# A change to a kernel

A Trainium2 kernel in raw Bass. Each change is traced through the code before it is run; then its result is given, and at the end why.

## The kernel

This version passes the check below. Parts that the changes do not touch are left out, as marked.

~~~python
from contextlib import ExitStack
import numpy as np
import concourse.bass as bass
from concourse import mybir
# ... lines 5 to 11 stand in the diff
ACT = mybir.ActivationFunctionType
AX = mybir.AxisListType.X
P = 128
HEADS, DH = 8, 16
# ... lines 16 to 23 stand in the diff
    T = B * N
    E, _, HID = w1.shape
    NT = T // P
    TPB = N // P
    HC = HID // P
    CAP = int(CAP_FACTOR * T / E)
    CHUNKS = [(c * P, min(P, CAP - c * P)) for c in range(-(-CAP // P))]
    NC = len(CHUNKS)
    LAST, HALF = NC - 1, P // 2
    assert CHUNKS[LAST][1] <= HALF and E % 2 == 0
    TE = NT * E
    ROW = C + 2 * E
    SPILL = (2 + E) * T
    MAJ = 32
    SUB = P // MAJ
# ... lines 39 to 47 stand in the diff
    QUARTERS = [(q * NT // 4, (q + 1) * NT // 4) for q in range(4)]
    X_PARTS = [(0, 1), (1, 2), (2, B // 2), (B // 2, B)]
    def part_of(b):
        return next(n for n, (_, end) in enumerate(X_PARTS) if b < end)
    assert C == P and TE == P and HEADS * DH == C
    x_d = x.rearrange("b l w c -> (b l w) c").rearrange("(t p) c -> p t c", p=P)
    out_rows = out.rearrange("b l w c -> (b l w) c")
    out_d = out_rows.rearrange("(t p) c -> p t c", p=P)
    table = nc.dram_tensor("table", [T, ROW], F32, kind="Internal").ap()
    table_d = table.rearrange("(t p) c -> p t c", p=P)
    parts = nc.dram_tensor("parts", [SPILL + (E // 2 + 1) * P, C], F32, kind="Internal").ap()
    parts_d = parts[0:2 * T, :].rearrange("(k t p) c -> p k t c", k=2, p=P)
    parts_flat = parts[0:2 * T, :].rearrange("(p t) c -> p (t c)", p=P)
    with ExitStack() as ctx:
        def sb(name, shape, dt=F32):
            return ctx.enter_context(nc.sbuf_tensor(name, shape, dt))
        def sem(name):
            return ctx.enter_context(nc.semaphore(name))
# ... lines 66 to 71 left out
        b2_sb = sb("b2_sb", [P, E, C])
        w1_sb = sb("w1_sb", [C, E, HID])
        w2_sb = sb("w2_sb", [P, E, HC, C])
        ident = sb("ident", [P, P])
        ones = sb("ones", [P, P])
        head_mask = sb("head_mask", [P, P])
        sqrt_first = sb("sqrt_first", [P, 1])
        head_mean = sb("head_mean", [P, P])
        upto = sb("upto", [P, P], BF16)
        warm_rhs = sb("warm_rhs", [P, 512], BF16)
# ... lines 82 to 88 stand in the diff
        token16 = sb("token16", [P, NT], F16)
        iota_maj = sb("iota_maj", [P, MAJ, NT], U16)
        iota_cm = sb("iota_cm", [P, CM, NT], U16)
# ... lines 92 to 98 stand in the diff
        eps = sb("eps", [P, 2])
        zero1 = sb("zero1", [P, 1])
        col_mean = sb("col_mean", [P, P])
        w_h = sb("w_h", [C, 3 * C])
        w_c = sb("w_c", [C, 3 * C])
        w_sum = sb("w_sum", [C, 2 * HEADS])
        q_rows = sb("q_rows", [1, 2, HEADS, DH])
        q_cols = sb("q_cols", [P, 2])
        kbeta_rows = sb("kbeta_rows", [P, HEADS, DH])
# ... lines 108 to 112 left out
        xT = sb("xT", [C, T])
        q_work = sb("q_work", [P, 2, T])
# ... lines 115 to 130 left out
        rows = sb("rows", [P, NT, ROW])
# ... lines 132 to 140 left out
        prob = sb("prob", [P, NT, E])
        g1 = sb("g1", [P, NT, E])
        g2 = sb("g2", [P, NT, E])
        g3 = sb("g3", [P, NT, E])
        g4 = sb("g4", [P, NT, E])
        s1 = sb("s1", [P, NT])
        s2 = sb("s2", [P, NT])
        s3 = sb("s3", [P, NT])
        s4 = sb("s4", [P, NT])
        s5 = sb("s5", [P, NT])
        choice = sb("choice", [P, NT, E])
# ... lines 152 to 166 stand in the diff
        fits = sb("fits", [P, E, NT])
        first_rows = sb("first_rows", [P, 1], U32)
        first_gather = w_h[:, 0:ROW]
        pos = sb("pos", [P, E, NT])
        slot = sb("slot", [P, E, NT], U16)
        maj = sb("maj", [P, E, NT], U16)
        cm = sb("cm", [P, E, NT], U16)
        oh_maj = sb("oh_maj", [P, E, MAJ, NT], F16)
        oh_cm = sb("oh_cm", [P, E, CM, NT], F16)
        oh_tok = sb("oh_tok", [P, E, CM, NT], F16)
        grid = [sb(f"grid{g}", [P, SUB, e1 - e0, NC], F16) for g, (e0, e1) in enumerate(GROUPS)]
# ... lines 178 to 182 left out
        xgT = sb("xgT", [C, 2, CAP])
        hid = sb("hid", [P, 2, HC, CAP])
# ... lines 185 to 192 left out
        banks = [ctx.enter_context(nc.psum_tensor(f"bank{i}", [P, 512], F32)) for i in range(8)]
        ps_T, ps_q, ps_kv, ps_d, ps_o, ps_T1, ps_qss, misc = banks
# ... lines 195 to 203 left out
        ps_cnt = banks[7]
        x_in = [sem(f"x_in{n}") for n in range(len(X_PARTS))]
        wqkv_in, vecs_in, gate_in, b_in, w1_in, w2_in = (sem(n) for n in (
            "wqkv_in", "vecs_in", "gate_in", "b_in", "w1_in", "w2_in"))
        pool_step, dve_step = sem("pool_step"), sem("dve_step")
        ident_ready, const_ready, warm_ready = sem("ident_ready"), sem("const_ready"), sem("warm_ready")
        wh_ready, wv_ready, wmean_done, wc_ready, vec_ready, gatec_ready = (
            sem("wh_ready"), sem("wv_ready"), sem("wmean_done"), sem("wc_ready"), sem("vec_ready"), sem("gatec_ready"))
        rows_ready = sem("rows_ready")
        cols_T, cols_ready, eps_ready = sem("cols_T"), sem("cols_ready"), sem("eps_ready")
        gate_T, b1T_done = sem("gate_T"), sem("b1T_done")
        var_ready, std_ready, rstd_ready = sem("var_ready"), sem("std_ready"), sem("rstd_ready")
        T_done, T_copied = sem("T_done"), sem("T_copied")
        q_done, q_copied, kv_done, kv_copied = sem("q_done"), sem("q_copied"), sem("kv_done"), sem("kv_copied")
        qss_done, kqvar_ready, kqstd_ready, kqrstd_ready, kn_ready = (
            sem("qss_done"), sem("kqvar_ready"), sem("kqstd_ready"), sem("kqrstd_ready"), sem("kn_ready"))
        d_done, dots_ready, o_done, o_used, x1_ready = (
            sem("d_done"), sem("dots_ready"), sem("o_done"), sem("o_used"), sem("x1_ready"))
        var2_ready, std2_ready, shift2_ready, x2_ready = (
            sem("var2_ready"), sem("std2_ready"), sem("shift2_ready"), sem("x2_ready"))
        T1_done, T1_copied, logit_done = sem("T1_done"), sem("T1_copied"), sem("logit_done")
        shifted_ready, exp_ready, routed_ready = sem("shifted_ready"), sem("exp_ready"), sem("routed_ready")
        compared, summed, member_ready, run_done = (
            sem("compared"), sem("summed"), sem("member_ready"), sem("run_done"))
        onehot_ready, grid_done, grid_ready, index_done, index_ready = (
            sem("onehot_ready"), sem("grid_done"), sem("grid_ready"), sem("index_done"), sem("index_ready"))
        pair_gathered = [sem(f"pair_gathered{g}") for g in range(E // 2)]
# ... lines 231 to 237 stand in the diff
        second_in = [sem(f"second_in{q}") for q in range(4)]
        summed_out, out_done = sem("summed_out"), sem("out_done")
        block = ctx.enter_context(nc.Block())
        def img(b):
            return slice(b * TPB, (b + 1) * TPB)
        def cols(b):
            return slice(b * N, (b + 1) * N)
        def xg_chunk(e, c):
            if c < LAST:
# ... lines 247 to 254 left out
        def index_at(e, c):
            e0, _ = group_of(e)
# ... lines 257 to 264 left out
        def _(sp):
            for n, (b0, b1_) in enumerate(X_PARTS):
# ... lines 267 to 270 left out
                if n == 1:
                    for k, v in enumerate((q_gamma, q_beta, k_gamma, k_beta)):
# ... lines 273 to 282 left out
            for n in range(4):
                sp.dma_start(parts_flat[:, n * 8 * C:(n + 1) * 8 * C], zeros[:, :]).then_inc(cleared, 16)
            sp.wait_ge(x2_ready, NT)
            sp.wait_ge(routed_ready, 2)
            sp.dma_start(table_d, rows[:, :, :]).then_inc(table_out, 16)
            sp.wait_ge(table_out, 16)
            sp.wait_ge(cleared, 64)
            sp.wait_ge(put_early, 16 * EARLY_PUTS)
            for q, (t0, t1) in enumerate(QUARTERS):
                sp.dma_start(first_part[:, t0:t1, :], parts_d[:, 0, t0:t1, :]).then_inc(first_in[q], 16)
            sp.wait_ge(put_last, 16 * NC)
            for q, (t0, t1) in enumerate(QUARTERS):
                sp.dma_start(second_part[:, t0:t1, :], parts_d[:, 1, t0:t1, :]).then_inc(second_in[q], 16)
            for q, (t0, t1) in enumerate(QUARTERS):
                sp.wait_ge(summed_out, q + 1)
                sp.dma_start(out_d[:, t0:t1, :], x1[:, t0:t1, :]).then_inc(out_done, 16)
            sp.wait_ge(out_done, 64)
        @block.gpsimd
        def _(pool):
            steps = [0]
            def link(ins):
                steps[0] += 1
                ins.then_inc(pool_step, 1)
                pool.wait_ge(pool_step, steps[0])
# ... lines 307 to 309 left out
            link(pool.memset(ident[:, :], 0.0))
            pool.affine_select(out=ident[:, :], in_=ident[:, :], compare_op=ALU.not_equal, fill=1.0,
                               base=0, pattern=[[-1, P]], channel_multiplier=1).then_inc(ident_ready, 1)
            pool.memset(col_mean[:, :], 1.0 / C)
            link(pool.memset(ones[:, :], 1.0))
            hm = head_mask[:, :].rearrange("p (h d) -> p h d", d=DH)
            link(pool.affine_select(out=hm, in_=ones[:, :].rearrange("p (h d) -> p h d", d=DH),
                                    compare_op=ALU.is_ge, fill=0.0, base=0,
                                    pattern=[[-DH, HEADS], [0, DH]], channel_multiplier=1))
# ... lines 319 to 342 stand in the diff
                pool.affine_select(out=own_block[:, :], in_=own_block[:, :], compare_op=ALU.is_ge, fill=0.0, base=MAJ - 1,
# ... lines 344 to 354 stand in the diff
                pool.wait_ge(kv_copied, 4 * b + 2)
                pool.wait_ge(kqrstd_ready, b + 1)
                link(pool.tensor_tensor(by_head(kn[:, img(b), :]), by_head(kv[:, img(b), 0:C]),
                                        kq_rstd[:, img(b), 0, :].unsqueeze(3).broadcast_to([P, TPB, HEADS, DH]), ALU.mult))
                pool.tensor_tensor(by_head(kn[:, img(b), :]), by_head(kn[:, img(b), :]),
                                   vecs[:, 2, :].unsqueeze(1).unsqueeze(1).broadcast_to([P, TPB, HEADS, DH]),
                                   ALU.mult).then_inc(kn_ready, 1)
            def residual(b):
                pool.wait_ge(o_used, b + 1)
                pool.tensor_tensor(x1[:, img(b), :], att[:, img(b), :], xb[:, img(b), :], ALU.add).then_inc(x1_ready, 1)
            pool.memset(zeros[:, :], 0.0).then_inc(zeros_ready, 1)
            pool.memset(y_tail[:, :, :], 0.0)
            pool.iota(tail_rows[:, :], [[P, TAILS]], base=SPILL, channel_multiplier=1)
            pool.iota(third_up[:, :], [[T, E]], base=3 * T, channel_multiplier=0, allow_small_or_imprecise_dtypes=True)
            pool.iota(spill_id[:, :, :], [[P, NT], [T, E]], base=2 * T, channel_multiplier=1,
                      allow_small_or_imprecise_dtypes=True)
            pool.wait_ge(vecs_in, 64)
            pool.tensor_copy(kbeta_rows[:, :, :],
                             vecs[:, 3, :].unsqueeze(1).broadcast_to([P, HEADS, DH])).then_inc(vec_ready, 1)
            for s in range(STEPS):
                if live(s - 3):
# ... lines 376 to 382 stand in the diff
                    pool.indirect_dma_start(
                        out=xg_chunk(e, c), out_offset=None, in_=table,
                        in_offset=bass.IndirectOffsetOnAxis(ap=index[:, index_at(e, c):index_at(e, c) + 1], axis=0)).then_inc(gathered[e], 16)
                else:
                    pool.indirect_dma_start(
# ... lines 388 to 401 stand in the diff
                    pool.wait_ge(cleared, 64)
                for c in range(LAST):
                    at = e % 2 * LAST + c
                    pool.wait_ge(y_ready, NC * e + c + 1)
                    pool.indirect_dma_start(
                        out=parts, out_offset=bass.IndirectOffsetOnAxis(
                            ap=xg_rows[:, e // 2, at, C + E + e:C + E + e + 1], axis=0),
                        in_=y[:, e, c, :], in_offset=None).then_inc(done, 16)
                if e % 2 == 1 or e == E - 2:
                    tail, _ = tail_of(e)
# ... lines 412 to 416 left out
            pool.wait_ge(table_out, 16)
            pool.indirect_dma_start(out=first_gather, out_offset=None, in_=table,
                                    in_offset=bass.IndirectOffsetOnAxis(ap=first_rows[:, 0:1], axis=0)
# ... lines 420 to 424 left out
            assert sum(GATHERS_AFTER) == len(order)
# ... lines 426 to 434 left out
        def _(act):
            def copy_xT(b):
                act.wait_ge(T_done, b + 1)
                act.activation(xT[:, cols(b)], ps_T[:, 0:N], ACT.Copy).then_inc(T_copied, 1)
# ... lines 439 to 444 left out
            act.activation(w_h[:, 2 * C:3 * C], wqkv[:, 2 * C:3 * C], ACT.Copy).then_inc(wv_ready, 1)
# ... lines 446 to 448 left out
            act.activation(q_rows[:, :, :, :], vecs[0:1, 0:2, :].unsqueeze(2).broadcast_to([1, 2, HEADS, DH]),
                           ACT.Copy).then_inc(rows_ready, 1)
            act.wait_ge(cols_T, 1)
            act.activation(q_cols[:, :], ps_small[:, 0:2], ACT.Copy).then_inc(cols_ready, 1)
            act.wait_ge(cols_ready, 1)
            for s in range(STEPS):
# ... lines 455 to 458 left out
                if live(s):
                    act.wait_ge(q_done, s + 1)
                    act.activation(qsqT[:, cols(s)], ps_q[:, 0:N], ACT.Square).then_inc(q_copied, 1)
                    act.activation(qT[:, cols(s)], ps_q[:, 0:N], ACT.Copy, scale=q_cols[:, 0:1]).then_inc(q_copied, 1)
# ... lines 463 to 466 left out
                if live(s):
                    src = ps_kv[:, :].rearrange("p (t c) -> p t c", t=TPB)
                    act.wait_ge(kv_done, s + 1)
                    act.activation(ksq[:, img(s), :], src[:, :, 0:C], ACT.Square).then_inc(kv_copied, 1)
                    act.activation(kv[:, img(s), 0:C], src[:, :, 0:C], ACT.Copy).then_inc(kv_copied, 1)
                    act.wait_ge(rstd_ready, s + 1)
                    for i in range(TPB):
                        t = s * TPB + i
                        act.activation(kv[:, t, C:2 * C], src[:, i, C:2 * C], ACT.Copy,
                                       scale=rstd[:, t:t + 1]).then_inc(kv_copied, 1)
                if live(s - 4):
                    act.wait_ge(T1_done, s - 3)
                    act.activation(x1T[:, cols(s - 4)], ps_T1[:, 0:N], ACT.Copy).then_inc(T1_copied, 1)
            act.wait_ge(var2_ready, 1)
            act.activation(std2[:, :], mv2[:, :, 1], ACT.Sqrt, bias=eps[:, 1:2]).then_inc(std2_ready, 1)
            act.wait_ge(shifted_ready, 1)
            act.activation(expd[:, :, :], shifted[:, :, :], ACT.Exp).then_inc(exp_ready, 1)
            act.wait_ge(shift2_ready, 1)
            for t in range(NT):
                act.activation(rows[:, t, 0:C], x1[:, t, :], ACT.Identity, bias=shift2[:, t:t + 1],
                               scale=rstd2[:, t:t + 1]).then_inc(x2_ready, 1)
# ... lines 488 to 493 stand in the diff
                if e == 1:
                    tokens_in(1)
                for c in range(HC):
                    act.wait_ge(h_done, HC * e + c + 1)
                    if e >= 2 and c == 0:
                        act.wait_ge(y_done, NC * (e - 1))
                    act.activation(hid[:, e % 2, c, :], ps_h[c][:, 0:CAP], ACT.Gelu,
                                   bias=b1T[:, e * HC + c:e * HC + c + 1]).then_inc(h_ready, 1)
        @block.vector
        def _(dve):
            steps = [0]
            def link(ins):
                steps[0] += 1
                ins.then_inc(dve_step, 1)
                dve.wait_ge(dve_step, steps[0])
# ... lines 509 to 516 left out
            def stats_rest(b):
                dve.wait_ge(var_ready, b + 1)
                dve.tensor_scalar(eps_var[:, img(b)], mv[:, img(b), 1], LN_C_EPS, LN_H_EPS, ALU.add, ALU.mult)
# ... lines 520 to 524 left out
            link(dve.tensor_reduce(w_sum[:, :], wv, AX, ALU.add))
            dve.scalar_tensor_tensor(w_h[:, 0:2 * C].rearrange("p (h d) -> p h d", d=DH),
                                     w_sum[:, :].unsqueeze(2).broadcast_to([C, 2 * HEADS, DH]), -1.0 / DH, wv,
                                     ALU.mult, ALU.add).then_inc(wh_ready, 1)
# ... lines 529 to 532 left out
            dve.tensor_tensor(w_c[:, :], w_h[:, :], ps_T1[:, 0:3 * C], ALU.subtract).then_inc(wc_ready, 1)
# ... lines 534 to 536 left out
            for s in range(STEPS):
                if live(s - 1):
                    b = s - 1
                    token_part = eps_var[:, img(b)].unsqueeze(2).broadcast_to([P, TPB, HEADS])
                    dve.wait_ge(kv_copied, 4 * b + 1)
                    link(dve.tensor_reduce(kss[:, img(b), :], ksq[:, img(b), :].rearrange("p t (h d) -> p t h d", d=DH),
                                           AX, ALU.add))
                    dve.scalar_tensor_tensor(kq_var[:, img(b), 0, :], kss[:, img(b), :], 1.0 / DH, token_part,
                                             ALU.mult, ALU.add)
                    dve.wait_ge(qss_done, b + 1)
                    dve.scalar_tensor_tensor(kq_var[:, img(b), 1, :],
                                             ps_qss[:, 0:TPB * HEADS].rearrange("p (t h) -> p t h", h=HEADS), 1.0 / DH,
                                             token_part, ALU.mult, ALU.add).then_inc(kqvar_ready, 1)
                if s == 1:
                    dve.wait_ge(gate_in, 32)
                    link(dve.tensor_reduce(gate_sum[:, :], gate_rows[:, :], AX, ALU.add))
                    dve.scalar_tensor_tensor(gate_c[:, :], gate_sum[:, :].broadcast_to([E, C]), -1.0 / C, gate_rows[:, :],
                                             ALU.mult, ALU.add).then_inc(gatec_ready, 1)
# ... lines 555 to 557 left out
                if live(s - 3):
# ... lines 559 to 561 left out
                    dve.tensor_tensor(att[:, img(b), :].rearrange("p t (h d) -> p t h d", d=DH),
                                      ps_o[:, 0:TPB * P].rearrange("p (t h d) -> p t h d", h=HEADS, d=DH),
                                      kq_rstd[:, img(b), 1, :].unsqueeze(3).broadcast_to([P, TPB, HEADS, DH]), ALU.mult)
                    dve.tensor_tensor(xb[:, img(b), :], x_sb[:, img(b), :],
                                      ps_o[:, TPB * P:TPB * P + P].unsqueeze(1).broadcast_to([P, TPB, P]),
                                      ALU.add).then_inc(o_used, 1)
# ... lines 568 to 570 left out
                if live(s - 2):
                    b = s - 2
                    dve.wait_ge(d_done, b + 1)
                    dve.tensor_tensor(dots[:, b, :], ps_d[:, 0:P], head_mean[:, :], ALU.mult).then_inc(dots_ready, 1)
# ... lines 575 to 590 left out
            def per_tile(s):
                return s[:, :].unsqueeze(2).broadcast_to([P, NT, E])
            dve.wait_ge(logit_done, B)
            link(dve.tensor_tensor(logit[:, :, :], ps_logit.rearrange("p (t e) -> p t e", e=E), per_tile(rstd2), ALU.mult))
            link(dve.tensor_tensor(logit[:, :, :], logit[:, :, :],
                                   gate_bias[:, :].unsqueeze(1).broadcast_to([P, NT, E]), ALU.add))
            link(dve.tensor_reduce(s1[:, :], logit[:, :, :], AX, ALU.max))
            dve.tensor_tensor(shifted[:, :, :], logit[:, :, :], per_tile(s1), ALU.subtract).then_inc(shifted_ready, 1)
            dve.scalar_tensor_tensor(shift2[:, :], mv2[:, :, 0], -1.0, rstd2[:, :], ALU.mult, ALU.mult).then_inc(shift2_ready, 1)
            dve.wait_ge(exp_ready, 1)
            dve.scalar_tensor_tensor(g1[:, :, :], expd[:, :, :], 1.0, expd[:, :, :], ALU.is_lt, ALU.mult)
            link(dve.tensor_scalar(g2[:, :, :], expd[:, :, :], 1.0, None, ALU.is_ge))
            dve.tensor_reduce(s2[:, :], g1[:, :, :], AX, ALU.max)
            link(dve.tensor_reduce(s3[:, :], g2[:, :, :], AX, ALU.add))
            link(dve.scalar_tensor_tensor(s4[:, :], s3[:, :], TOPK - 0.5, s2[:, :], ALU.is_ge, ALU.max))
# ... lines 606 to 612 stand in the diff
            dve.tensor_tensor(g1[:, :, :], expd[:, :, :], per_tile(s4), ALU.is_gt)
            link(dve.tensor_tensor(g3[:, :, :], g3[:, :, :], per_tile(s5), ALU.add))
# ... lines 615 to 665 stand in the diff
                                   ALU.mult, ALU.add).then_inc(member_ready, 1)
            link(dve.tensor_scalar(last_equal[:, :, :], member[:, 1], -FAR, None, ALU.mult))
            dve.wait_ge(run_done, 1)
            run = ps_run.rearrange("p (k e t) -> p k e t", k=2, e=E)
            dve.scalar_tensor_tensor(fits[:, :, :], run[:, 1], float(CAP), last_equal[:, :, :], ALU.is_le, ALU.mult)
            link(dve.tensor_scalar(pos[:, :, :], run[:, 1], float(CAP), FAR - 1.0, ALU.min, ALU.add))
            link(dve.tensor_tensor(pos[:, :, :], pos[:, :, :], run[:, 0], ALU.add))
# ... lines 673 to 678 stand in the diff
                link(dve.tensor_tensor(oh_cm[:, e0:e1, :, t0:t1],
                                       cm[:, e0:e1, t0:t1].unsqueeze(2).broadcast_to([P, m, CM, n]),
                                       iota_cm[:, :, t0:t1].unsqueeze(1).broadcast_to([P, m, CM, n]), ALU.is_equal))
                dve.tensor_tensor(oh_tok[:, e0:e1, :, t0:t1].rearrange("p e n t -> p (e n) t"),
                                  oh_cm[:, e0:e1, :, t0:t1].rearrange("p e n t -> p (e n) t"),
                                  token16[:, t0:t1].unsqueeze(1).broadcast_to([P, m * CM, n]), ALU.mult)
            def onehot_maj(g, t0=0, t1=NT):
                e0, e1 = GROUPS[g]
                m, n = e1 - e0, t1 - t0
                dve.tensor_tensor(oh_maj[:, e0:e1, :, t0:t1],
                                  maj[:, e0:e1, t0:t1].unsqueeze(2).broadcast_to([P, m, MAJ, n]),
                                  iota_maj[:, :, t0:t1].unsqueeze(1).broadcast_to([P, m, MAJ, n]),
                                  ALU.is_equal).then_inc(onehot_ready, 1)
            def copy_grid(g):
                e0, e1 = GROUPS[g]
                m = e1 - e0
                rows_of = slice(0, MAJ * m)
                dve.wait_ge(grid_done, g + 1)
                dve.tensor_tensor(grid[g][rows_of, :, :, :],
                                  ps_grids[g][rows_of, 0:CM * m].rearrange("p (e c b) -> p b e c", b=SUB, c=NC),
                                  own_block[rows_of, 0:m].unsqueeze(1).unsqueeze(3).broadcast_to([MAJ * m, SUB, m, NC]),
                                  ALU.mult).then_inc(grid_ready, 1)
# ... lines 701 to 708 left out
            def tokens_in(e):
# ... lines 710 to 712 left out
                dve.tensor_copy(xgT[:, e % 2, :], ps_x[:, 0:CAP]).then_inc(xgT_ready, 1)
            def weigh_bias(e):
                at, last = e % 2 * HALF, CHUNKS[LAST][1]
                tail = slice(at, at + last)
# ... lines 717 to 721 left out
                dve.tensor_copy(tail_rows[to:to + last, slot_of:slot_of + 1],
                                xg_rows[tail, e // 2, 2 * LAST, C + E + e:C + E + e + 1])
                dve.tensor_tensor(wb2[:, e % 2, 0:LAST, :], b2_sb[:, e, :].unsqueeze(1).broadcast_to([P, LAST, C]),
                                  xg[:, e // 2, mine, C + e:C + e + 1].broadcast_to([P, LAST, C]), ALU.mult)
                link(dve.tensor_scalar(wb2[tail, e % 2, LAST, :], b2_sb[tail, e, :], xg[tail, e // 2, 2 * LAST, C + e:C + e + 1],
                                       None, ALU.mult))
            def tokens_out(e):
                for c, (_, n) in enumerate(CHUNKS):
# ... lines 730 to 734 left out
                    dve.scalar_tensor_tensor(target, ps_ys[(NC * e + c) % 2][own, 0:C],
                                             xg_chunk(e, c)[:, C + e:C + e + 1], wb2[own, e % 2, c, :],
                                             ALU.mult, ALU.add).then_inc(y_ready, 1)
# ... lines 738 to 761 left out
            for q, (t0, t1) in enumerate(QUARTERS):
                dve.wait_ge(first_in[q], 16)
                ins = dve.tensor_tensor(x1[:, t0:t1, :], x1[:, t0:t1, :], first_part[:, t0:t1, :], ALU.add)
            link(ins)
            for q, (t0, t1) in enumerate(QUARTERS):
                dve.wait_ge(second_in[q], 16)
                dve.tensor_tensor(x1[:, t0:t1, :], x1[:, t0:t1, :], second_part[:, t0:t1, :],
                                  ALU.add).then_inc(summed_out, 1)
        @block.tensor
        def _(pe):
            def keep_warm(bank, times, width=512):
                for _ in range(times):
                    pe.matmul(bank[:, 0:width], warm_rhs[:, 0:P], warm_rhs[:, 0:width], start=True, stop=True)
# ... lines 775 to 783 left out
            def project(b):
# ... lines 785 to 792 left out
                for i in range(TPB):
                    t = b * TPB + i
                    ins = pe.matmul(ps_kv[:, i * 2 * C:(i + 1) * 2 * C], xT[:, t * P:(t + 1) * P],
                                    w_c[:, C:3 * C], start=True, stop=True)
                ins.then_inc(kv_done, 1)
            def sum_q(b):
                pe.wait_ge(q_copied, 2 * b + 1)
                if b == 0:
                    pe.wait_ge(const_ready, 1)
# ... lines 802 to 822 left out
            def attend(b):
# ... lines 824 to 831 left out
                pe.matmul(ps_o[:, TPB * P:TPB * P + P], q_cols[:, 1:2].broadcast_to([P, P]), dots[:, b, :],
# ... lines 833 to 848 left out
            keep_warm(ps_d, 4)
            transpose_x(0)
            keep_warm(ps_d, 3)
            pe.wait_ge(wv_ready, 1)
            pe.wait_ge(wh_ready, 1)
            pe.wait_ge(const_ready, 1)
# ... lines 855 to 860 left out
            keep_warm(ps_d, 2)
# ... lines 862 to 871 left out
                    correlate(s - 2)
                if s == 2:
                    pe.wait_ge(gatec_ready, 1)
                    pe.wait_ge(cols_ready, 1)
                    pe.transpose(ps_small[:, 8:8 + E], gate_c[:, :], ident[0:E, 0:E]).then_inc(gate_T, 1)
                if live(s - 4):
                    transpose_x1(s - 4)
                if live(s - 5):
                    gate(s - 5)
# ... lines 881 to 899 stand in the diff
            keep_warm(ps_kv, 1)
            pe.wait_ge(member_ready, 2)
            pe.matmul(ps_run, ones16[:, :], members[:, :, :, :].rearrange("p k e t -> p (k e t)"), start=False, stop=False)
            pe.matmul(gt.rearrange("p (e t) -> p e t", e=E), minus16[:, :], all_gt, start=False, stop=False)
            pe.matmul(eq.rearrange("p (e t) -> p e t", e=E), ones16[:, :], all_gt, start=False, stop=True).then_inc(run_done, 1)
            keep_warm(ps_kv, 10)
            def find_tokens(g, t0=0, t1=NT):
                e0, e1 = GROUPS[g]
                pe.wait_ge(onehot_ready, g + 2 if g else 1 + t0 // (NT // 2))
# ... lines 909 to 911 left out
                for t in range(t0, t1):
                    ins = pe.matmul(ps_grids[g][0:MAJ * m, 0:CM * m], majors[:, :, t], minors[:, :, t],
                                    start=(t == 0), stop=(t == NT - 1))
                if t1 == NT:
                    ins.then_inc(grid_done, 1)
            def spread_tokens(g):
# ... lines 918 to 921 left out
                for b in range(SUB):
                    ins = pe.matmul(ps_indexes[g][:, 0:n], spread[0:MAJ * m, b, :],
                                    grid[g][0:MAJ * m, b, :, :].rearrange("p e c -> p (e c)"),
                                    start=(b == 0), stop=(b == SUB - 1))
                ins.then_inc(index_done, 1)
                for odd in range(2):
                    half = slice(odd * HALF, (odd + 1) * HALF)
                    for b in range(SUB // 2):
                        ins = pe.matmul(ps_tails[g][half, 0:m // 2], spread[0:MAJ * m, b, 0:HALF],
                                        grid[g][0:MAJ * m, b, odd::2, LAST], start=(b == 0), stop=(b == SUB // 2 - 1))
                ins.then_inc(index_done, 1)
            def tokens_in(e):
# ... lines 934 to 937 left out
                for c, (at, n) in enumerate(CHUNKS):
# ... lines 939 to 942 left out
            def up_chunk(e, c):
                if e >= 1:
                    pe.wait_ge(h_ready, HC * (e - 1) + c + 1)
                pe.matmul(ps_h[c][:, 0:CAP], w1_sb[:, e, c * P:(c + 1) * P], xgT[:, e % 2, :],
# ... lines 947 to 999 left out
~~~

## The check

Each version is built for the chip and then run in the instruction-level simulator with its race detector on. The run must end, and the outputs must be finite and agree with the reference within bounds. A version can fail by a data race, a semaphore race, a deadlock, NaN or inf, wrong values, a read of memory that it has not written, or a refusal by the build. The simulator fills memory that was never written with NaN and refuses most reads of bytes that still belong to an earlier tile. The race detector takes semaphore waits and drains, with what follows from them, as order. Queue order serves between TensorE's matmuls and transposes, except in the row-tile case below; on another engine it does not order a compute instruction's write after an earlier compute instruction's read, whatever the distance. It also counts as data races, when nothing orders them, two engines on one PSUM bank and 32-partition quadrant, reads included; two matmuls from different row tiles of one tiling mode into one bank and quadrant; and two Pool instructions in which different Q7 cores both read or both write the same 16 partitions, the cores being counted from each operand's start partition. A wait on an engine's compute instruction covers its earlier compute instructions. Most reads of SBUF or PSUM bytes last written under another tensor's name are refused, padding included.

## Change 1, to the kernel above

~~~diff
--- before.py
+++ after.py
@@ -5,7 +5,6 @@
 F32 = mybir.dt.float32
 F16 = mybir.dt.float16
 BF16 = mybir.dt.bfloat16
-I32 = mybir.dt.int32
 U16 = mybir.dt.uint16
 U32 = mybir.dt.uint32
 ALU = mybir.AluOpType
@@ -16,8 +15,7 @@
 TOPK = 2
 CAP_FACTOR = 1.2
 LN_C_EPS, LN_H_EPS, LN_T_EPS = 1e-6, 1e-5, 1e-5
-UPPER_DIGITS = (4, 4, 3, 3)
-LOWER_DIGITS = (3, 3, 3, 3, 4)
+HALF_BITS, DIGIT_BITS = 15, 3
 def build(nc, x, w_qkv, q_gamma, q_beta, k_gamma, k_beta, gate_w, gate_b, w1, b1, w2, b2, out):
     B, L, W, C = x.shape
     N = L * W
@@ -39,9 +37,10 @@
     CM = NC * SUB
     GROUPS = ((0, 2), (2, 4), (4, 8))
     PER_PAIR = 2 * NC + 1
-    ROUNDS = [(half, sum(ds[i + 1:]), d) for half, ds in enumerate((UPPER_DIGITS, LOWER_DIGITS)) for i, d in enumerate(ds)]
+    PER_HALF = HALF_BITS // DIGIT_BITS
+    ROUNDS = [(half, HALF_BITS - DIGIT_BITS * (i + 1)) for half in range(2) for i in range(PER_HALF)]
     NR = len(ROUNDS)
-    CAND = 2 ** max(d for _, _, d in ROUNDS) - 1
+    CAND = 2 ** DIGIT_BITS - 1
     FAR = 4096.0
     CUTS = (0, 3 * NT // 8, 3 * NT // 4, NT)
     GATHERS_AFTER = (10, 3, 4, 3)
@@ -82,7 +81,6 @@
         ones16 = sb("ones16", [P, P], BF16)
         minus16 = sb("minus16", [P, P], BF16)
         minus_far = sb("minus_far", [P, P], BF16)
-        token_id = sb("token_id", [P, NT])
         spill_id = sb("spill_id", [P, NT, E])
         third_up = sb("third_up", [P, E])
         zeros = sb("zeros", [P, 8 * C])
@@ -92,7 +90,8 @@
         fold64 = sb("fold64", [P, P // 2])
         fold32 = sb("fold32", [P, MAJ])
         own_block = sb("own_block", [P, P // MAJ])
-        digits = sb("digits", [P, CAND, E])
+        steps_of = sb("steps_of", [P, NR, CAND, E])
+        first_cand = sb("first_cand", [P, 3, CAND, E], U16)
         tile_run = sb("tile_run", [P, 2, E, NT])
         expert_run = sb("expert_run", [P, TE])
         spread = sb("spread", [P, SUB, P], F16)
@@ -152,15 +151,15 @@
         rows_index = rows[:, :, C + E:ROW].bitcast(U32)
         upper = sb("upper", [P, NT, E], U16)
         lower = sb("lower", [P, NT, E], U16)
-        below_all = sb("below_all", [P, NT, E], U16)
-        same_upper = sb("same_upper", [P, NT, E], U16)
+        top16 = sb("top16", [P, NT, E], U16)
+        bit15 = sb("bit15", [P, NT, E], U16)
+        lower1 = sb("lower1", [P, NT, E], U16)
+        above = sb("above", [P, NT, E])
         keys = sb("keys", [P, NT, E], U16)
         cand = sb("cand", [P, 2, CAND, E], U16)
+        cand_full = sb("cand_full", [P, 2, CAND, E], U16)
         hits = sb("hits", [P, 2, CAND, NT, E], BF16)
         best = sb("best", [P, NR + 2, CAND + 1, E])
-        thr_upper = sb("thr_upper", [P, E], I32)
-        thr_lower = sb("thr_lower", [P, E], I32)
-        thr = sb("thr", [P, E], I32)
         member = sb("member", [P, 2, E, NT], BF16)
         members = sb("members", [P, 2, E, NT], BF16)
         last_equal = sb("last_equal", [P, E, NT])
@@ -231,7 +230,8 @@
         gathered = [sem(f"gathered{e}") for e in range(E)]
         xgT_done, xgT_ready, h_done, h_ready, y_done, y_ready = (
             sem("xgT_done"), sem("xgT_ready"), sem("h_done"), sem("h_ready"), sem("y_done"), sem("y_ready"))
-        table_out, cleared, chosen = sem("table_out"), sem("cleared"), sem("chosen")
+        table_out, cleared, weights_ready = sem("table_out"), sem("cleared"), sem("weights_ready")
+        search_const, count_const, slot_const = sem("search_const"), sem("count_const"), sem("slot_const")
         pool_started = sem("pool_started")
         zeros_ready, put_early, put_last = sem("zeros_ready"), sem("put_early"), sem("put_last")
         first_in = [sem(f"first_in{q}") for q in range(4)]
@@ -319,24 +319,38 @@
             link(pool.affine_select(out=hm, in_=hm, compare_op=ALU.is_ge, fill=0.0, base=DH - 1,
                                     pattern=[[DH, HEADS], [0, DH]], channel_multiplier=-1))
             pool.tensor_scalar(head_mean[:, :], head_mask[:, :], 1.0 / N, None, ALU.mult).then_inc(const_ready, 1)
-            def late_constants():
+            def search_constants():
+                pool.memset(ones16[:, :], 1.0)
+                pool.memset(minus16[:, :], -1.0)
+                pool.memset(best[:, :, 0, :], 0.0)
+                link(pool.memset(expert_run[:, :], 1.0))
+                pool.memset(expert_run[:, :].rearrange("p (t e) -> p t e", e=E)[:, :, 0:1], 0.0)
+                pool.memset(best[:, PER_HALF + 1, 0, :], 1.0)
+                for r, (half, shift) in enumerate(ROUNDS):
+                    unit = 2 ** shift if half or shift == 0 else 2 ** (shift - 1)
+                    ins = pool.iota(steps_of[:, r, :, :], [[unit, CAND], [0, E]], base=unit, channel_multiplier=0,
+                                    allow_small_or_imprecise_dtypes=True)
+                for k, (unit, base) in enumerate(((2 ** (HALF_BITS - DIGIT_BITS - 1), 0), (2 ** (HALF_BITS - DIGIT_BITS), 0),
+                                                  (2 ** (HALF_BITS - DIGIT_BITS), 1))):
+                    ins = pool.iota(first_cand[:, k, :, :], [[unit, CAND], [0, E]], base=unit + base, channel_multiplier=0,
+                                    allow_small_or_imprecise_dtypes=True)
+                ins.then_inc(search_const, 1)
+            def count_constants():
                 link(pool.memset(upto[:, :], 0.0))
                 pool.affine_select(out=upto[:, :], in_=upto[:, :], compare_op=ALU.is_ge, fill=-1.0,
                                    base=0, pattern=[[1, P]], channel_multiplier=-1)
-                pool.memset(ones16[:, :], 1.0)
-                pool.memset(minus16[:, :], -1.0)
-                pool.iota(first_rows[:, :], [[0, 1]], base=0, channel_multiplier=1)
                 link(pool.memset(minus_far[:, :], 0.0))
                 pool.affine_select(out=minus_far[:, :], in_=minus_far[:, :], compare_op=ALU.not_equal, fill=-FAR,
                                    base=0, pattern=[[-1, P]], channel_multiplier=1)
-                pool.memset(tile_run[:, :, :, :], 1.0)
-                pool.memset(best[:, :, 0, :], 0.0)
-                pool.memset(expert_run[:, :], 1.0)
-                pool.iota(digits[:, :, :], [[1, CAND], [0, E]], base=1, channel_multiplier=0, allow_small_or_imprecise_dtypes=True)
-                pool.iota(token_id[:, :], [[P, NT]], base=0, channel_multiplier=1, allow_small_or_imprecise_dtypes=True)
+                link(pool.memset(tile_run[:, :, :, :], 1.0))
+                pool.memset(tile_run[:, :, :, 0:1], 0.0).then_inc(count_const, 1)
+            def slot_constants():
+                pool.iota(first_rows[:, :], [[0, 1]], base=0, channel_multiplier=1)
                 pool.iota(token16[:, :], [[P, NT]], base=0, channel_multiplier=1, allow_small_or_imprecise_dtypes=True)
-                pool.iota(iota_maj[:, :, :], [[1, MAJ], [0, NT]], base=0, channel_multiplier=0, allow_small_or_imprecise_dtypes=True)
                 pool.iota(iota_cm[:, :, :], [[1, CM], [0, NT]], base=0, channel_multiplier=0, allow_small_or_imprecise_dtypes=True)
+                pool.iota(iota_maj[:, :, :], [[1, MAJ], [0, NT]], base=0, channel_multiplier=0,
+                          allow_small_or_imprecise_dtypes=True).then_inc(slot_const, 1)
+            def fold_constants():
                 pool.memset(spread[:, :, :], 0.0)
                 link(pool.affine_select(out=own_block[:, :], in_=ones[:, 0:P // MAJ], compare_op=ALU.is_ge, fill=0.0, base=0,
                                         pattern=[[-MAJ, P // MAJ]], channel_multiplier=1))
@@ -344,11 +358,10 @@
                                    pattern=[[MAJ, P // MAJ]], channel_multiplier=-1)
                 link(pool.tensor_tensor(fold64[:, :], ident[:, 0:P // 2], ident[:, P // 2:P], ALU.add))
                 link(pool.tensor_tensor(fold32[:, :], fold64[:, 0:MAJ], fold64[:, MAJ:2 * MAJ], ALU.add))
-                pool.memset(tile_run[:, :, :, 0:1], 0.0)
-                pool.memset(expert_run[:, :].rearrange("p (t e) -> p t e", e=E)[:, :, 0:1], 0.0)
                 for b in range(SUB):
                     ins = pool.tensor_copy(spread[:, b, b * MAJ:(b + 1) * MAJ], fold32[:, :])
-                ins.then_inc(const_ready, 1)
+                ins.then_inc(slot_const, 1)
+            constants_at = {4: search_constants, 5: count_constants, 6: slot_constants, 7: fold_constants}
             def scale_k(b):
                 def by_head(a):
                     return a.rearrange("p t (h d) -> p t h d", d=DH)
@@ -376,7 +389,8 @@
                     residual(s - 3)
                 if live(s - 1):
                     scale_k(s - 1)
-            late_constants()
+                if s in constants_at:
+                    constants_at[s]()
             def gather(e, c):
                 pool.wait_ge(index_ready, 2 * GROUPS.index(group_of(e)) + (1 if c < LAST else 2))
                 if c < LAST:
@@ -388,14 +402,6 @@
                         out=xg[:, e // 2, 2 * LAST, :], out_offset=None, in_=table,
                         in_offset=bass.IndirectOffsetOnAxis(ap=index[:, tail_index_at(e):tail_index_at(e) + 1], axis=0)
                     ).then_inc(pair_gathered[e // 2], 16)
-            pool.wait_ge(chosen, 1)
-            pool.tensor_copy(rows[:, :, C:C + E], g3[:, :, :]).then_inc(routed_ready, 1)
-            link(pool.tensor_scalar(choice[:, :, :], choice[:, :, :], float(T), None, ALU.mult))
-            link(pool.tensor_tensor(choice[:, :, :], choice[:, :, :],
-                                    third_up[:, :].unsqueeze(1).broadcast_to([P, NT, E]), ALU.subtract))
-            link(pool.tensor_tensor(choice[:, :, :], choice[:, :, :], g4[:, :, :], ALU.mult))
-            link(pool.tensor_tensor(choice[:, :, :], choice[:, :, :], spill_id[:, :, :], ALU.add))
-            pool.tensor_copy(rows_index, choice[:, :, :]).then_inc(routed_ready, 1)
             def put(e):
                 done = put_last if e == E - 1 else put_early
                 if e == 0:
@@ -488,6 +494,8 @@
             def tokens_in(e):
                 act.wait_ge(xgT_done, e + 1)
                 act.activation(xgT[:, e % 2, :], ps_x[:, 0:CAP], ACT.Copy).then_inc(xgT_ready, 1)
+            act.wait_ge(weights_ready, 1)
+            act.activation(rows[:, :, C:C + E], g3[:, :, :], ACT.Copy).then_inc(routed_ready, 1)
             act.activation(gelu_first[:, :], eps[:, 0:1], ACT.Gelu)
             tokens_in(0)
             for e in range(E):
@@ -606,7 +614,7 @@
             link(dve.tensor_tensor(g2[:, :, :], expd[:, :, :], per_tile(s4), ALU.is_equal))
             dve.tensor_scalar(s5[:, :], s3[:, :], TOPK - 0.5, None, ALU.is_lt)
             dve.tensor_reduce(s1[:, :], expd[:, :, :], AX, ALU.add)
-            dve.wait_ge(const_ready, 2)
+            dve.wait_ge(search_const, 1)
             link(dve.tensor_tensor_scan(g3[:, :, :].rearrange("p t e -> p (t e)"), expert_run[:, :],
                                         g2[:, :, :].rearrange("p t e -> p (t e)"), 0.0, ALU.mult, ALU.add))
             dve.reciprocal(s2[:, :], s1[:, :])
@@ -615,51 +623,70 @@
             dve.tensor_tensor(prob[:, :, :], expd[:, :, :], per_tile(s2), ALU.mult)
             link(dve.scalar_tensor_tensor(g4[:, :, :], g3[:, :, :], float(TOPK), g2[:, :, :], ALU.is_le, ALU.mult))
             link(dve.tensor_tensor(g4[:, :, :], g4[:, :, :], g1[:, :, :], ALU.add))
-            link(dve.tensor_tensor(g3[:, :, :], g4[:, :, :], prob[:, :, :], ALU.mult))
+            dve.tensor_tensor(g3[:, :, :], g4[:, :, :], prob[:, :, :], ALU.mult).then_inc(weights_ready, 1)
+            dve.wait_ge(weights_ready, 1)
             bits = g3[:, :, :].rearrange("p t e -> p (t e)").bitcast(U16).rearrange("p (t e h) -> p t e h", e=E, h=2)
-            link(dve.tensor_copy(upper[:, :, :], bits[:, :, :, 1]))
-            for r, (half, shift, d) in enumerate(ROUNDS):
-                n = 2 ** d - 1
-                found = best[:, r + half, 0, :]
-                if (half, r) == (1, len(UPPER_DIGITS)):
-                    upper_found = best[:, r, 0, :].unsqueeze(1).broadcast_to([P, NT, E])
-                    dve.tensor_tensor(below_all[:, :, :], upper[:, :, :], upper_found, ALU.is_gt)
-                    link(dve.tensor_tensor(same_upper[:, :, :], upper[:, :, :], upper_found, ALU.is_equal))
-                    dve.tensor_copy(thr_upper[:, :], best[:, r, 0, :])
-                    link(dve.tensor_tensor(same_upper[:, :, :], same_upper[:, :, :], lower[:, :, :], ALU.mult))
-                    dve.scalar_tensor_tensor(keys[:, :, :], below_all[:, :, :], float(2 ** 16 - 1), same_upper[:, :, :],
-                                             ALU.mult, ALU.max)
-                    dve.tensor_scalar(thr_upper[:, :], thr_upper[:, :], 16, None, ALU.logical_shift_left)
-                link(dve.scalar_tensor_tensor(cand[:, r % 2, 0:n, :], digits[:, 0:n, :], float(2 ** shift),
-                                              found.unsqueeze(1).broadcast_to([P, n, E]), ALU.mult, ALU.add))
-                source = keys if half else upper
-                for t0, t1 in zip(CUTS, CUTS[1:]):
-                    dve.tensor_tensor(hits[:, r % 2, 0:n, t0:t1, :],
-                                      source[:, t0:t1, :].unsqueeze(1).broadcast_to([P, n, t1 - t0, E]),
-                                      cand[:, r % 2, 0:n, :].unsqueeze(2).broadcast_to([P, n, t1 - t0, E]),
-                                      ALU.is_ge).then_inc(compared, 1)
+            link(dve.tensor_copy(top16[:, :, :], bits[:, :, :, 1]))
+            def beside_counts(r):
                 if r == 0:
-                    dve.tensor_copy(lower[:, :, :], bits[:, :, :, 0])
+                    dve.tensor_scalar(bit15[:, :, :], bits[:, :, :, 0], float(2 ** HALF_BITS), None, ALU.is_ge)
+                if 1 <= r < PER_HALF - 1:
+                    link(dve.tensor_scalar(cand_full[:, r % 2, :, :], cand[:, r % 2, :, :], 2.0, None, ALU.mult))
                 if r == 1:
+                    dve.tensor_scalar(lower[:, :, :], bits[:, :, :, 0], 2 ** HALF_BITS - 1, None, ALU.bitwise_and)
+                if r == 2:
+                    dve.tensor_scalar(lower1[:, :, :], lower[:, :, :], 1.0, None, ALU.add)
+                if r == 3:
+                    dve.scalar_tensor_tensor(upper[:, :, :], top16[:, :, :], 2.0, bit15[:, :, :], ALU.mult, ALU.add)
+                if r == 4:
                     dve.tensor_tensor_scan(choice[:, :, :].rearrange("p t e -> p (t e)"), expert_run[:, :],
-                                           g4[:, :, :].rearrange("p t e -> p (t e)"), 0.0, ALU.mult,
-                                           ALU.add).then_inc(chosen, 1)
-                if r == 2:
+                                           g4[:, :, :].rearrange("p t e -> p (t e)"), 0.0, ALU.mult, ALU.add)
+                if r == 5:
+                    dve.scalar_tensor_tensor(choice[:, :, :], choice[:, :, :], float(T),
+                                             third_up[:, :].unsqueeze(1).broadcast_to([P, NT, E]), ALU.mult, ALU.subtract)
+                if r == 6:
+                    dve.tensor_tensor(choice[:, :, :], choice[:, :, :], g4[:, :, :], ALU.mult)
+                if r == 7:
+                    dve.tensor_tensor(rows_index, choice[:, :, :], spill_id[:, :, :], ALU.add).then_inc(routed_ready, 1)
+                if r == 8:
                     dve.wait_ge(b1T_done, 1)
                     dve.tensor_copy(b1T[:, :], ps_T[:, 0:E * HC])
+            for r, (half, shift) in enumerate(ROUNDS):
+                found = best[:, r + half, 0, :]
+                first, last = r % PER_HALF == 0, shift == 0
+                if half and first:
+                    upper_found = best[:, r, 0, :].unsqueeze(1).broadcast_to([P, NT, E])
+                    link(dve.tensor_tensor(above[:, :, :], upper[:, :, :], upper_found, ALU.subtract))
+                    link(dve.scalar_tensor_tensor(above[:, :, :], above[:, :, :], float(2 ** HALF_BITS), lower1[:, :, :],
+                                                  ALU.mult, ALU.add))
+                    link(dve.tensor_scalar(keys[:, :, :], above[:, :, :], 0.0, float(2 ** 16 - 1), ALU.max, ALU.min))
+                if half:
+                    compare, source = (first_cand[:, 2] if first else cand[:, r % 2]), keys
+                    weigh = compare
+                else:
+                    compare, source = (first_cand[:, 0] if first else cand[:, r % 2]), (upper if last else top16)
+                    weigh = first_cand[:, 1] if first else compare if last else cand_full[:, r % 2]
+                if not first:
+                    link(dve.scalar_tensor_tensor(compare, found.unsqueeze(1).broadcast_to([P, CAND, E]), 1.0 if half or last else 0.5,
+                                                  steps_of[:, r, :, :], ALU.mult, ALU.add))
+                for t0, t1 in zip(CUTS, CUTS[1:]):
+                    dve.tensor_tensor(hits[:, r % 2, :, t0:t1, :],
+                                      source[:, t0:t1, :].unsqueeze(1).broadcast_to([P, CAND, t1 - t0, E]),
+                                      compare.unsqueeze(2).broadcast_to([P, CAND, t1 - t0, E]),
+                                      ALU.is_ge).then_inc(compared, 1)
+                beside_counts(r)
                 dve.wait_ge(summed, r + 1)
-                link(dve.scalar_tensor_tensor(best[:, r + half, 1:1 + n, :],
-                                              ps_cnt[:, 0:n * E].rearrange("p (n e) -> p n e", e=E), CAP - 0.5,
-                                              cand[:, r % 2, 0:n, :], ALU.is_ge, ALU.mult))
-                link(dve.tensor_reduce(best[:, r + half + 1, 0, :], best[:, r + half, 0:1 + n, :].rearrange("p n e -> p e n"),
+                link(dve.scalar_tensor_tensor(best[:, r + half, 1:1 + CAND, :],
+                                              ps_cnt[:, 0:CAND * E].rearrange("p (n e) -> p n e", e=E), CAP - 0.5,
+                                              weigh, ALU.is_ge, ALU.mult))
+                link(dve.tensor_reduce(best[:, r + half + 1, 0, :], best[:, r + half, :, :].rearrange("p n e -> p e n"),
                                        AX, ALU.max))
-            link(dve.tensor_copy(thr_lower[:, :], best[:, NR + 1, 0, :]))
-            link(dve.tensor_tensor(thr[:, :], thr_lower[:, :], thr_upper[:, :], ALU.bitwise_or))
-            weight = g3[:, :, :].rearrange("p t e -> p e t")
-            threshold = thr[:, :].bitcast(F32).unsqueeze(2).broadcast_to([P, E, NT])
+            weight = keys[:, :, :].rearrange("p t e -> p e t")
+            threshold = best[:, NR + 1, 0, :].unsqueeze(2).broadcast_to([P, E, NT])
             dve.tensor_tensor(member[:, 0], weight, threshold, ALU.is_gt)
             dve.tensor_tensor(member[:, 1], weight, threshold, ALU.is_equal).then_inc(member_ready, 1)
             dve.wait_ge(member_ready, 1)
+            dve.wait_ge(count_const, 1)
             dve.tensor_tensor_scan(members[:, :, :, :].rearrange("p k e t -> p (k e t)"),
                                    tile_run[:, :, :, :].rearrange("p k e t -> p (k e t)"),
                                    member[:, :, :, :].rearrange("p k e t -> p (k e t)"), 0.0,
@@ -673,6 +700,7 @@
             link(dve.tensor_tensor(slot[:, :, :], pos[:, :, :], fits[:, :, :], ALU.add))
             dve.tensor_scalar(cm[:, :, :], slot[:, :, :], MAJ.bit_length() - 1, None, ALU.logical_shift_right)
             link(dve.tensor_scalar(maj[:, :, :], slot[:, :, :], MAJ - 1, None, ALU.bitwise_and))
+            dve.wait_ge(slot_const, 2)
             def onehot_tok(g, t0=0, t1=NT):
                 e0, e1 = GROUPS[g]
                 m, n = e1 - e0, t1 - t0
@@ -881,19 +909,19 @@
             pe.wait_ge(b_in, 32)
             pe.transpose(ps_T[:, 0:E * HC], b1_rows[:, :], ident[0:E * HC, 0:E * HC]).then_inc(b1T_done, 1)
             keep_warm(ps_kv, 20)
-            pe.wait_ge(const_ready, 2)
-            for r, (_, _, d) in enumerate(ROUNDS):
-                n = 2 ** d - 1
+            pe.wait_ge(search_const, 1)
+            for r in range(NR):
                 for part, (t0, t1) in enumerate(zip(CUTS, CUTS[1:])):
                     pe.wait_ge(compared, (len(CUTS) - 1) * r + part + 1)
                     for t in range(t0, t1):
-                        ins = pe.matmul(ps_cnt[:, 0:n * E], ones16[:, :], hits[:, r % 2, 0:n, t, :],
+                        ins = pe.matmul(ps_cnt[:, 0:CAND * E], ones16[:, :], hits[:, r % 2, :, t, :],
                                         start=(t == 0), stop=(t == NT - 1))
                 ins.then_inc(summed, 1)
-                keep_warm(ps_kv, 6, 2 * P)
+                keep_warm(ps_kv, 3)
             keep_warm(ps_kv, 6)
             gt, eq = (ps_run[:, k * TE:(k + 1) * TE] for k in range(2))
             all_gt = members[:, 0, :, NT - 1].unsqueeze(2).broadcast_to([P, E, NT])
+            pe.wait_ge(count_const, 1)
             pe.wait_ge(member_ready, 1)
             pe.matmul(ps_run, upto[:, :], member[:, :, :, :].rearrange("p k e t -> p (k e t)"), start=True, stop=False)
             pe.matmul(gt, minus_far[:, :], member[:, 0, :, :].rearrange("p e t -> p (e t)"), start=False, stop=False)
~~~

### Trace

1. The hunks, in order.
- Imports: `I32` goes.
- Constants: the digit tuples become `HALF_BITS, DIGIT_BITS = 15, 3`.
- Rounds: `ROUNDS` becomes ten (half, shift) pairs and `CAND` becomes 7.
- Buffers out: `token_id`, `digits`, `below_all`, `same_upper`, `thr_upper`, `thr_lower`, `thr`. Buffers in: `steps_of`, `first_cand`, `top16`, `bit15`, `lower1`, `above`, `cand_full`.
- Semaphores: `chosen` goes; `weights_ready`, `search_const`, `count_const`, `slot_const` come.
- Pool: late constants are split into four functions run at s = 4..7; the routing arithmetic leaves.
- ACT: copies `g3` into `rows[:, :, C:C+E]`.
- DVE: new key search, routing indices, new waits.
- PE: ten rounds on `ps_cnt`, with new waits.

2. Sizes. `TE == P`, and `E // 2` tail pairs with `GROUPS` ending at 8 give E = 8, NT = 16, T = 2048. `best` falls from 11·16·8·4 = 5632 B to 12·8·8·4 = 3072 B, `hits` from 7680 B to 3584 B; `steps_of` adds 2240 B and `first_cand` 336 B, plus a few 256 and 512 B tiles. Space does not grow materially. `ps_cnt` uses 56 columns, inside its bank.

3. Pool constants. `best[:, :, 0, :]` is zeroed, then `link(pool.memset(expert_run...))` waits on a later instruction, which covers it; only then are `expert_run`'s zero column and `best[:, 6, 0, :] = 1.0` written. The last iota raises `search_const`. In `count_constants` each in-place `affine_select` follows a linked memset, and `tile_run` is linked before its zero column. In `fold_constants` the `spread` memset is covered by the links before the copies. All operands start at partition 0, so each Q7 core keeps its partitions.

4. Are all four functions reached? `STEPS` is not printed, but Pool needs live(s − 3) for every image and `gate(s - 5)` runs in the PE loop. NT = 16 and TPB ≤ 2 (`ps_kv` holds TPB·256 columns) give B ≥ 8, so s = 7 occurs. The functions wait only on `pool_step`, so no cycle is added there.

5. Readers of the constants. DVE waits `search_const` before `expert_run`, `best`, `steps_of`, `first_cand`; the same wait covers `third_up` and `spill_id`, issued earlier on Pool. PE waits it before `ones16`, and waits `count_const` before `upto` and `minus_far`; `minus16` is among the search constants. DVE waits `count_const` before `tile_run`. `dve.wait_ge(slot_const, 2)` stands before the one-hots and covers `iota_cm`, `iota_maj`, `token16`, `own_block`. PE's `spread` comes after `grid` is made by DVE; its waits lie in the left-out lines 918–921, unchanged.

6. `first_rows` is read by a Pool DMA. Is its iota finished? The links in `fold_constants` wait on later Pool instructions before that DMA, which closes it.

7. Do two-source semaphores admit a race? `routed_ready` gets one increment from ACT and one from DVE; SP waits for 2, so both are required. `slot_const` gets two from Pool and DVE waits for 2. Printed waits on `const_ready` now ask only for 1, its new maximum.

8. Upper half. Weights are at most 1.0, so `top16` ≤ 0x3F80 = 16256 and `upper` = 2·top16 + bit15 ≤ 32513, which is 15 bits. Round 0: compare is 2048·k against `top16`, weigh is 4096·k; upper ≥ 4096k exactly when top16 ≥ 2048k. Rounds 1–3: compare is found/2 + k·2^(shift−1), and `cand_full` doubles it; shifts 9, 6, 3 keep everything integral. Round 4: shift 0, compare is found + k against `upper`. `upper` is written in `beside_counts(3)`, after `bit15` at r = 0, and the links ending round 3 cover it before round 4 reads it.

9. Candidate buffers. `cand` is first written at r = 1 (slot 1) and r = 2 (slot 0), each linked before comparison. `cand_full` is linked at r = 1, 2, 3, precisely the rounds where `weigh` selects it. Rounds 0 and 5 use `first_cand`, so no unwritten read occurs.

10. Lower half. At r = 5, `upper_found` is `best[:, 5, 0]`, written by round 4's reduce. `above` = (upper − found)·32768 + lower + 1. Equal upper gives 1..32768; smaller upper gives ≤ 0, clamped to 0; larger gives ≥ 32769, clamped to 65535. `found` for r = 5 is `best[:, 6, 0]` = 1, matching `first_cand[:, 2]` = 1 + 4096k. Thresholds run 1..32768, all below the keys of larger uppers. Large sums lose fp32 bits only where the clamp decides anyway. The base 1 always has at least CAP hits, since round 4's found value did (or is 0, when all tokens count).

11. The end. r = 9 reads `best[10]` and reduces into `best[:, 11, 0]`, which is `best[:, NR + 1, 0]`. `keys > thr` and `keys == thr` reproduce the fp32 order of the weights, including zero weights as key 1 with threshold 1.

12. `hits` and `ps_cnt`. `hits[r%2]` is rewritten at r + 2, after DVE has waited `summed` for r. PE overwrites `ps_cnt` for r + 1 only after `compared` increments that follow DVE's linked read. Three parts per round (cuts 0, 6, 12, 16) match `(len(CUTS) - 1) * r + part + 1`. The keep-warm matmuls write `ps_kv`, used so before.

13. Routing indices. Scan at r = 4, then ·T − third_up at r = 5, ·g4 at r = 6, + spill_id at r = 7; links at each round's end order them. A chosen pair gives cT − 3T − eT + 2T + eT + token = (c−1)T + token; an unchosen one gives 2T + eT + token. All are nonnegative integers, exact in fp32, stored as U32 by DVE. Pool no longer touches `choice`, so removing `chosen` leaves no printed reader unordered.

14. ACT's `g3` copy waits `weights_ready`, which rides on the producing instruction; no printed line rewrites `g3` later. It follows the x2 loop, whose `shift2` and `rstd2` DVE supplies before `weights_ready`, so no cycle. Columns C:C+E are disjoint from the others in `rows`.

15. Does `b1T` at r = 8 come too late? PE cannot leave round 9 until DVE's r = 9 compares, issued after that copy, so `ps_T` is not rewritten earlier on any printed line. ACT's Gelu waits `h_done`, downstream of gathers that follow DVE's grids.

16. Old `const_ready` 2 implied all Pool steps were done. `x1`, `kn` and their successors have their own `x1_ready` and `kn_ready`; `y_tail` and `tail_rows` precede `search_const`.

17. Operands. `bitwise_and` has U16 in and out with an integer scalar, like `maj`; other new operations are ordinary arithmetic with mixed dtypes starting at partition 0. DVE's PSUM reads take one PSUM input each.

18. No fault was found. The riskiest new access is round 4's read of `upper`, closed by round 3's `link(dve.tensor_reduce(best[:, r + half + 1, 0, :]...))`; the next is the split `routed_ready`, closed by SP's wait for 2. The forecast is a pass, with unseen lines and aliases the remaining risk.

Verdict before the run: it passes the check (chance of passing: 85 in 100).

### Result

The version passed the check. It also gave the right result on a Trainium2 chip.

## Why change 1 passed

A near version failed with a data race:

~~~text
RaceCondition: Single-core race (core 0)
READ(cand_full) without proper synchronization with prior op WRITE(cand_full) which is DVE instruction #177, but this READ is only synchronized with DVE instructions through #176.
Prior Instruction I-951 : DVE TensorScalarPtr out=[dt.uint16@cand_full_set+56:[[112, 128], [1, 56]]] in=[dt.uint16@cand_set+56:[[112, 128], [1, 56]], 2] op0=AluOpType.mult reverse0=False op1=AluOpType.bypass reverse1=False apply_transpose=False is_tensor_scalar_addr=False is_scalar_tensor_tensor=False is_tensor_tensor_scan=False negate_second_output=False 
[cut]
~~~

From that version to this one:

~~~diff
--- before.py
+++ after.py
@@ -6,5 +6,4 @@
 F16 = mybir.dt.float16
 BF16 = mybir.dt.bfloat16
-I32 = mybir.dt.int32
 U16 = mybir.dt.uint16
 U32 = mybir.dt.uint32
@@ -633,5 +632,5 @@
                     dve.tensor_scalar(bit15[:, :, :], bits[:, :, :, 0], float(2 ** HALF_BITS), None, ALU.is_ge)
                 if 1 <= r < PER_HALF - 1:
-                    dve.tensor_scalar(cand_full[:, r % 2, :, :], cand[:, r % 2, :, :], 2.0, None, ALU.mult)
+                    link(dve.tensor_scalar(cand_full[:, r % 2, :, :], cand[:, r % 2, :, :], 2.0, None, ALU.mult))
                 if r == 1:
                     dve.tensor_scalar(lower[:, :, :], bits[:, :, :, 0], 2 ** HALF_BITS - 1, None, ALU.bitwise_and)
~~~

The near version breaks on `cand_full`, as the message says. In rounds 1 to 3, `beside_counts(r)` writes it after the three comparisons, and the same round reads it back as `weigh` when it fills `best`. Between them stands `dve.wait_ge(summed, r + 1)`. `summed` rises from PE matmuls that waited for `compared`, so it vouches for DVE only up to the last comparison, and the doubling comes after that. The passing version closes this with `link(dve.tensor_scalar(cand_full[:, r % 2, :, :], ...))`, whose increment and wait on `dve_step` cover the write itself.

The near version lacks only that `link`, apart from the unused `I32`. Its message names a `cand_full` write, #177, at offset 56, which is slot 1 and so round 1 or 3, and says the read is synchronised only through #176, likely the third comparison. The reader is not printed; it is likely the `best` instruction with `weigh` as operand.

The rule comes from the message and the Trainium skill: the VectorE page says the pipeline drain does not make a same-engine read-after-write safe. The page also reports that one intervening DVE operation removed the stale read it measured, and here one stands between the doubling and the read in each of the three rounds, so the failure shown is the detector's. The near version on a chip is not run. The other `beside_counts` results that DVE reads back, such as `lower` and `upper`, are read only after later links.

The trace in hindsight. Step 9 decided it: "`cand_full` is linked at r = 1, 2, 3" is the line that separates this version from the near one. The step did not say why `summed` cannot replace that link, and step 18 ranked `upper` and `routed_ready` as riskier. Steps 4, 5, 14, 15 and 16 leaned in part on lines left out: `STEPS`, the waits before `spread`, and unseen users of `g3`, `ps_T`, `x1` and `kn`. The result settles those for this kernel, in the simulator and for the output on the chip.

To carry over. When a change slips side work between an engine's last signalled instruction and its wait on another engine's reply, check that the reply covers that work; if it does not and the next instruction reads its result, a wait that covers the work or an explicit drain must stand between them.
